# A change to a kernel

A Trainium2 kernel in raw Bass. Each change is traced through the code before it is run; then its result is given, and at the end why.

## The inputs

From the reference program:

~~~python
kernel_name = 'mk_seq_postln_d1_jaxref_r4_b4b142'
~~~

The reference program's inputs, by name, type and shape:

~~~text
L0_attn_x: float32 [1, 4096, 256]
L0_attn_norm_w: float32 [2, 256]
L0_attn_in_proj_w: float32 [2, 1024, 256]
L0_attn_conv_w: float32 [2, 512, 4]
L0_attn_conv_b: float32 [2, 512]
L0_attn_x_proj_w: float32 [2, 48, 512]
L0_attn_dt_w: float32 [2, 512, 16]
L0_attn_dt_b: float32 [2, 512]
L0_attn_A_log: float32 [2, 512, 16]
L0_attn_Dp: float32 [2, 512]
L0_attn_out_w: float32 [2, 256, 512]
L0_ffn_choice_w: float32 [8, 256]
L0_ffn_w1: float32 [8, 256, 512]
L0_ffn_w2: float32 [8, 512, 256]
~~~

## The kernel

This version passes the check below. Parts that the changes do not touch are left out, as marked.

~~~python
from contextlib import ExitStack
import concourse.bass as bass
from concourse import mybir
F32 = mybir.dt.float32
BF16 = mybir.dt.bfloat16
U32 = mybir.dt.uint32
ALU = mybir.AluOpType
ACT = mybir.ActivationFunctionType
AXX = mybir.AxisListType.X
P = 128
T = 4096
D = 256
DK = D // P
E = 512
ET = E // P
N = 16
R = 16
TAPS = 4
# ... lines 19 to 21 left out
TC = 256
NC = T // TC
GC = NL * NC
BT = 64
NB = TC // BT
TJ = TC // P
KV = BT + 64
HN = 8
NU = ET * NB
DBC = 96
# ... lines 32 to 38 stand in the diff
P_DTB = P_CB + ET
P_DP = P_DTB + ET
P_ALL = P_DP + ET
NX = 8
CAP = T * 2 // NX
F = 512
FK = F // P
TT = T // P
CG = CAP // P
# ... lines 48 to 54 left out
def take_waits(eng, waited):
    eng.sem_inc(waited, 1)
# ... lines 57 to 59 left out
def unit(u):
    return divmod(u, NB)
# ... lines 62 to 75 left out
def build_mamba(nc, ins, seq):
    with ExitStack() as ctx:
        def sb(name, shape, dt=F32):
            return ctx.enter_context(nc.sbuf_tensor(name, shape, dt))
# ... lines 80 to 82 left out
            return ctx.enter_context(nc.semaphore(name))
        c_dram = nc.dram_tensor("c_rows", [2, NB, N, BT], F32, kind="Internal").ap()
        w_in = sb("w_in", [P, DK, 2 * E])
        w_out = sb("w_out", [P, ET, D])
        w_xp = sb("w_xp", [P, ET, DBC])
        w_dt = sb("w_dt", [DBC, E])
        prm = [sb(f"prm{l}", [P, P_ALL]) for l in range(NL)]
# ... lines 90 to 96 stand in the diff
        x_in = sb("x_in", [P, TJ, D])
        xnT = [sb(f"xnT{q}", [P, DK, TC]) for q in range(2)]
        tmp1 = sb("tmp1", [P, ET * TC])
        t1 = tmp1[:, :].rearrange("p (e t) -> p e t", e=ET)
        tmp3 = sb("tmp3", [P, ET * (TC + TAPS - 1)])
        xb = tmp3[:, :].rearrange("p (e t) -> p e t", e=ET)
        t3 = tmp3[:, 0:ET * TC].rearrange("p (e t) -> p e t", e=ET)
        eps_col = sb("eps_col", [P, 1])
        one_col = sb("one_col", [P, 1])
        halo = sb("halo", [P, ET, TAPS - 1])
        xc = [sb(f"xc{q}", [P, ET, TC]) for q in range(2)]
        sz = [sb(f"sz{q}", [P, ET, TC]) for q in range(2)]
        dl = [sb(f"dl{q}", [P, ET, TC]) for q in range(2)]
        dbc = sb("dbc", [DBC, TC])
        mv = [[sb(f"mv{q}{b}", [KV, N, BT]) for b in range(NB)] for q in range(2)]
        ut = [[sb(f"ut{q}{b}", [KV, E]) for b in range(NB)] for q in range(2)]
        da = [sb(f"da{e}", [P, NB, N, BT]) for e in range(ET)]
        a0 = [sb(f"a0{e}", [P, NB, N]) for e in range(ET)]
        cb = sb("cb", [P, NB, N * BT])
        skip = sb("skip", [P, ET, P])
        wdiag = sb("wdiag", [P, ET, TAPS, P])
        first = sb("first", [P, ET, N])
        hlast = sb("hlast", [P, ET, N])
        y = [sb(f"y{q}", [P, ET, TC]) for q in range(2)]
        xo = sb("xo", [P, TJ, D])
        pv = [ps(f"pv{s}", [P, N, BT]) for s in range(2)]
        pp = [ps(f"pp{s}", [P, 2, TC]) for s in range(2)]
        flat = [t[:].rearrange("p e t -> p (e t)") for t in pp]
        pY = ps("pY", [P, 512])
        pD = ps("pD", [P, 512])
        s = {n: sem("s_" + n) for n in (
            "x_copied", "const_loaded", "ident_loaded", "carry_loaded", "w_x_loaded", "w_z_loaded", "w_xp_loaded",
            "w_out_loaded", "rate_loaded", "ln_ssq_done", "rstd_done", "rate", "zeroed", "x_loaded",
            "xn_done", "halo_done", "proj_done", "proj_read", "ut_zeroed",
            "xc_done", "exp_neg_done", "one_plus_done", "correction_done", "ln_done", "sum_done",
            "dl_done", "u_done", "bT_done", "moving_done", "c_stored", "exp_done", "a0_copied",
# ... lines 133 to 139 stand in the diff
            def steady(eng, start):
                with eng.Fori(0, (NC - 4) // 2) as i:
                    for j in range(2):
                        main(2 * i + (start + j), start + j)
            def run(eng):
                prologue()
                front(0, 0)
                for c in (0, 1):
                    main(c, c)
                steady(eng, 2)
                for c in range(NC - 2, NC + 2):
                    main(c, c)
                steady(eng, NC + 2)
                for c in (GC - 2, GC - 1):
                    main(c, c)
                post(GC - 1, GC - 1)
            return run
        AHEAD = {"own": 0, "front": 1, "pre": 2, "back": -1, "late": -2}
        def there(kind, c):
            return 0 <= c + AHEAD[kind] <= GC - 1
        def starts_layer(c):
            return c % NC == 0
        def slots(items, g, c):
            table = {}
            for slot, kind, f in items:
# ... lines 165 to 169 left out
        def _(sp):
            def start_x(c):
                sp.dma_start(x_in[:], ins["x"][c * TC:(c + 1) * TC, :].rearrange(
# ... lines 173 to 182 left out
            def load_x(g, c):
                if c:
                    sp.wait_ge(s["proj_done"], job_xt(g - 1, c - 1) + 1)
                    take_waits(sp, s["waited_sp"])
                if c <= NC:
                    sp.wait_ge(s["x_copied"], 16)
                if c >= NC:
                    sp.wait_ge(s["xo_stored"], 16 * (g - (NC - 1)))
                    take_waits(sp, s["waited_sp"])
                sp.dma_start(x_in[:], seq[bass.ds(g * TC, TC), :].rearrange(
                    "(j p) d -> p j d", p=P)).then_inc(s["x_loaded"], 16)
            def store_c(g, c):
                q = c % 2
                sp.wait_ge(s["proj_read"], job_xp(g) + 1)
                take_waits(sp, s["waited_sp"])
                sp.dma_start(c_dram[q].rearrange("b n t -> n b t"),
                             dbc[C_ROW:C_ROW + N, :].rearrange("n (b t) -> n b t", b=NB)
                             ).then_inc(s["c_stored"], 16)
            def load_c(g, c):
                q = c % 2
                sp.wait_ge(s["c_stored"], 16 * g + 16)
                take_waits(sp, s["waited_sp"])
                for b in range(NB):
                    if c:
                        sp.wait_ge(s["p_done"], NU * (g - 1) + (ET - 1) * NB + b + 1)
                        take_waits(sp, s["waited_sp"])
                    sp.dma_start(cb[:, b, :], c_dram[q, b].rearrange("n t -> (n t)")
                                 .partition_broadcast(P)).then_inc(cb_loaded[b], 16)
            def load_xo(g, c):
                if c:
                    sp.wait_ge(s["xo_stored"], 16 * g)
                    take_waits(sp, s["waited_sp"])
                else:
                    sp.wait_ge(s["x_copied"], 16)
                sp.dma_start(xo[:], seq[bass.ds(g * TC, TC), :].rearrange(
                    "(j p) d -> p j d", p=P)).then_inc(s["xo_loaded"], 16)
            def store_xo(g, c):
                sp.wait_ge(s["xo_done"], g + 1)
                take_waits(sp, s["waited_sp"])
                sp.dma_start(seq[bass.ds((g + NC) * TC, TC), :].rearrange(
                    "(j p) d -> p j d", p=P), xo[:]).then_inc(s["xo_stored"], 16)
            def prologue():
# ... lines 225 to 232 left out
            items = [("front", store_c),
                     ("late", store_xo),
                     ("pre2", load_x),
                     ("back", load_xo),
                     ("front", load_c)]
            def main(g, c):
# ... lines 239 to 241 left out
                for kind, f in items:
# ... lines 243 to 264 left out
            chunks(prologue, front, main, post)(sp)
            sp.wait_ge(s["xo_stored"], 16 * GC)
        @block.scalar
        def _(act):
            def prologue():
# ... lines 270 to 274 left out
            def set_diag(l):
                for e in range(ET):
                    for k in range(TAPS):
                        act.activation(wdiag[:, e, k, :], ident[:], ACT.Copy,
                                       scale=prm[l][:, P_CW + e * TAPS + k:P_CW + e * TAPS + k + 1]
                                       ).then_inc(s["diag_set"], 1)
            def set_skip(l):
                for e in range(ET):
                    act.activation(skip[:, e, :], ident[:], ACT.Copy,
# ... lines 284 to 293 left out
            def set_next_skip(g, c):
                if c == NC:
                    act.wait_ge(s["skip_done"], ET * NC)
# ... lines 297 to 303 left out
            def x_norm(g, c):
# ... lines 305 to 307 left out
                act.wait_ge(s["ln_ssq_done"], g + 1)
                act.activation(rstd[:], ln_ssq[:], ACT.Exp, scale=-0.5).then_inc(s["rstd_done"], 1)
                act.wait_ge(s["rstd_done"], g + 1)
                for j in range(TJ):
                    i = act.activation(x_in[:, j, :], x_in[:, j, :], ACT.Copy, scale=rstd[:, j:j + 1])
                i.then_inc(s["xn_done"], 1)
            def halo_front(g, c):
# ... lines 315 to 322 stand in the diff
                slot = job_xt(0, c) % 2
                if c >= 2:
                    act.wait_ge(s["proj_done"], job_z(g - 2, c - 2, 1) + 1)
                act.wait_ge(s["proj_done"], j + 1)
                for k in range(DK):
                    i = act.activation(xnT[q][:, k, :], pp[slot][:, k, :], ACT.Copy,
                                       scale=prm[c // NC][:, P_NORM + k:P_NORM + k + 1])
                i.then_inc(s["proj_read"], 1)
            def xb_copy(i):
                def f(g, c):
                    slot = job_x(0, c, i) % 2
                    act.wait_ge(s["proj_done"], job_x(g, c, i) + 1)
                    act.activation(xb[:, 2 * i:2 * i + 2, TAPS - 1:TAPS - 1 + TC], pp[slot][:], ACT.Copy
                                   ).then_inc(s["proj_read"], 1)
                return f
            def z_silu(i):
                def f(g, c):
                    q, slot = c % 2, job_z(0, c, i) % 2
                    if i == 0 and c >= 2:
                        act.wait_ge(s["gate_done"], ET * (g - 1))
                    act.wait_ge(s["proj_done"], job_z(g, c, i) + 1)
                    act.activation(sz[q][:, 2 * i:2 * i + 2, :], pp[slot][:], ACT.Silu
                                   ).then_inc(s["proj_read"], 1)
                return f
            def halo_keep(g, c):
                act.wait_ge(s["proj_read"], job_x(g, c, 1) + 1)
                act.wait_ge(s["halo_done"], g + 1)
                act.activation(halo[:], xb[:, :, TC:TC + TAPS - 1], ACT.Copy).then_inc(s["halo_set"], 1)
            def conv_out(i):
                def f(g, c):
                    slot = job_conv(0, c, i) % 2
                    act.wait_ge(s["proj_done"], job_conv(g, c, i) + 1)
                    for e in range(2):
                        et = 2 * i + e
                        o = act.activation(t1[:, et, :], pp[slot][:, e, :], ACT.Identity,
                                           bias=prm[c // NC][:, P_CB + et:P_CB + et + 1])
                    o.then_inc(s["proj_read"], 1)
                return f
            def xc_silu(g, c):
# ... lines 362 to 369 stand in the diff
                act.wait_ge(s["proj_done"], job_xp(g) + 1)
                if c:
                    act.wait_ge(s["c_stored"], 16 * g)
                act.activation(dbc[:], flat[job_xp(0) % 2][0:DBC, 0:TC], ACT.Copy).then_inc(s["proj_read"], 1)
            def softplus_in(g, c):
                q = c % 2
                if c:
# ... lines 377 to 391 left out
            def softplus_ln(g, c):
# ... lines 393 to 395 left out
            def ut_copy(b):
                def f(g, c):
                    q, j = c % 2, job_u(0, c, b)
                    if b == 0 and c >= 2:
                        act.wait_ge(s["v_done"], NU * (g - 1))
                    act.wait_ge(s["proj_done"], job_u(g, c, b) + 1)
                    rows = BT if b == 0 and starts_layer(c) else BT + N
                    act.activation(ut[q][b][0:rows, :], flat[j % 2][0:rows, :], ACT.Copy
                                   ).then_inc(s["proj_read"], 1)
                return f
            def exps(et, n0, n1):
                def f(g, c):
                    q = c % 2
                    if n0 == 0:
                        act.wait_ge(s["dl_done"], g + 1)
                        if c:
                            act.wait_ge(s["nsum_done"], ET * (g - 1) + et + 1)
                    for n in range(n0, n1):
                        ins_ = act.activation(da[et][:, :, n, :], dl[q][:, et, :].rearrange(
                            "p (b t) -> p b t", b=NB), ACT.Exp, scale=rate[c // NC][:, et, n:n + 1])
                    if n1 == N:
                        ins_.then_inc(s["exp_done"], 1)
# ... lines 418 to 424 stand in the diff
                square(0, 0)
                act.wait_ge(s["ident_loaded"], 16 * (1 + NL))
                x_norm(0, 0)
                xnT_scale(0, 0)
                halo_front(0, 0)
                set_diag(0)
                for f in (xb_copy(0), xb_copy(1), halo_keep):
# ... lines 432 to 434 left out
                for f in (conv_out(0), conv_out(1), xc_silu, exp_ln, dbc_copy, softplus_in, set_rates,
                          softplus_ln):
                    f(0, 0)
                for b in range(NB):
                    exps(0, b * (N // NB), (b + 1) * (N // NB))(0, 0)
                    ut_copy(b)(0, 0)
# ... lines 441 to 486 stand in the diff
                pe.wait_ge(s["ident_loaded"], 16 * (1 + NL))
            def ring(job, first):
                if first > 1:
                    pe.wait_ge(s["proj_read"], job - 1)
                return first % 2
            def x_transpose(g, c):
# ... lines 493 to 506 left out
            def x_part(i):
                def f(g, c):
                    j = job_x(0, c, i)
                    slot = ring(job_x(g, c, i), j if c == 0 else 2 + j % 2)
                    if i == 0:
                        pe.wait_ge(s["proj_read"], job_xt(g, c) + 1)
                        if starts_layer(c):
                            pe.wait_ge(s["w_x_loaded"], 16 * (c // NC + 1))
                    project(slot, c % 2, 2 * i * P)
                return f
            def conv(et):
                def f(g, c):
                    i, e = divmod(et, 2)
                    slot = job_conv(0, c, i) % 2
                    if starts_layer(c):
                        pe.wait_ge(s["diag_set"], ET * TAPS * (c // NC) + TAPS * (et + 1))
                    if e == 0:
                        ring(job_conv(g, c, i), 2 + slot)
                        pe.wait_ge(s["halo_done"], g + 1)
                        pe.wait_ge(s["proj_read"], job_x(g, c, i) + 1)
                    for k in range(TAPS):
                        mm = pe.matmul(pp[slot][:, e, :], wdiag[:, et, k, :], xb[:, et, k:k + TC],
                                       start=(k == 0), stop=(k == TAPS - 1))
                    if e == 1:
                        mm.then_inc(s["proj_done"], 1)
                return f
            def z_part(i):
                def f(g, c):
                    if i == 0 and starts_layer(c):
                        pe.wait_ge(s["w_z_loaded"], 16 * (c // NC + 1))
                    slot = ring(job_z(g, c, i), job_z(0, c, i))
                    project(slot, c % 2, E + 2 * i * P)
                return f
            def x_proj(g, c):
# ... lines 541 to 544 left out
                for e in range(ET):
                    mm = pe.matmul(flat[slot][0:DBC, 0:TC], w_xp[:, e, :], xc[q][:, e, :],
# ... lines 547 to 557 left out
            def b_transpose(g, c):
# ... lines 559 to 561 left out
                take_waits(pe, s["waited_pe"])
                for b in range(NB):
# ... lines 564 to 566 left out
            def u_block(b):
                def f(g, c):
                    q, slot = c % 2, ring(job_u(g, c, b), job_u(0, c, b))
                    if b == 0:
                        pe.wait_ge(s["u_done"], g + 1)
                    else:
                        pe.wait_ge(s["moving_done"], NB * g + b)
                    take_waits(pe, s["waited_pe"])
                    for e in range(ET):
                        mm = pe.transpose(flat[slot][0:BT, e * P:(e + 1) * P], t1[:, e, b * BT:(b + 1) * BT],
                                          ident[:])
                    if b or not starts_layer(c):
                        from_q, from_b = (q, b - 1) if b else (1 - q, NB - 1)
                        pe.wait_ge(s["proj_read"], (job_u(g, c, b - 1) if b else job_u(g - 1, c - 1, NB - 1)) + 1)
                        mm = pe.matmul(flat[slot][BT:BT + N, :], mv[from_q][from_b][:, :, BT - 1],
                                       ut[from_q][from_b][:], start=True, stop=True)
                    mm.then_inc(s["proj_done"], 1)
                return f
            def v_unit(g, c, u):
                q = c % 2
                et, b = unit(u)
                if u == 0 and c == 0:
                    pe.wait_ge(s["carry_loaded"], 16 * (2 * NB))
                    pe.wait_ge(s["padded"], 2 * NB)
                if u == 0 and c == NC:
                    pe.wait_ge(s["ut_zeroed"], 1)
                if et == 0:
                    pe.wait_ge(s["proj_read"], job_u(g, c, b) + 1)
                    pe.wait_ge(s["moving_done"], NB * g + b + 1)
                for h in range(N // HN):
                    if c or u >= 2:
                        pe.wait_ge(s["scan_done"], 2 * NU * g + 2 * u - 3 + h)
                    mm = pe.matmul(pv[u % 2][:, h * HN:(h + 1) * HN, :], ut[q][b][:, et * P:(et + 1) * P],
                                   mv[q][b][:, h * HN:(h + 1) * HN, :], start=True, stop=True)
                mm.then_inc(s["v_done"], 1)
            def skip_term(et):
                def f(g, c):
                    if c or et:
# ... lines 605 to 616 stand in the diff
                    mm.then_inc(s["nsum_done"], 1)
                return f
            def out_proj(j):
                def f(g, c):
                    q = c % 2
                    if j == 0:
                        pe.wait_ge(s["gate_done"], ET * (g + 1))
                        if c == GC - 1:
                            pe.wait_ge(s["xo_done"], g)
                        else:
                            pe.wait_ge(s["moving_done"], NB * (g + (2 if c == GC - 2 else 3)))
                        if c == 0:
                            pe.wait_ge(s["w_out_loaded"], 16)
                    for e in range(ET):
                        mm = pe.matmul(pD[:, j * D:(j + 1) * D], y[q][:, e, j * P:(j + 1) * P],
                                       w_out[:, e, :], start=(e == 0), stop=(e == ET - 1))
                    if j == TJ - 1:
                        mm.then_inc(s["out_done"], 1)
                return f
            def front(g, c):
                for f in (x_transpose, x_part(0), x_part(1), conv(0), conv(1), conv(2), conv(3), x_proj, dt_proj,
                          b_transpose):
                    f(g, c)
                pe.wait_ge(s["carry_loaded"], 16 * (2 * NB))
                pe.wait_ge(s["padded"], 2 * NB)
                for b in range(NB):
                    u_block(b)(g, c)
# ... lines 644 to 670 stand in the diff
                     (15, "pre", conv(2))]
            def main(g, c):
                table = slots(items, g, c)
                for u in range(NU):
                    v_unit(g, c, u)
                    for f in table.get(u, []):
                        f()
# ... lines 678 to 685 stand in the diff
                n_sum(3)(g, c)
                for j in range(TJ):
                    out_proj(j)(g, c)
            chunks(prologue, front, main, post)(pe)
        @block.vector
        def _(dve):
            dve.memset(eps_col[:], EPS)
            dve.memset(one_col[:], 1.0)
            dve.memset(zcol[:], 0.0).then_inc(s["zeroed"], 1)
            def correction(g, c):
                dve.wait_ge(s["ln_done"], g + 1)
                dve.scalar_tensor_tensor(t3, t3, -1.0, t1, ALU.add, ALU.subtract
# ... lines 698 to 703 left out
            def step_input(g, c):
# ... lines 705 to 707 left out
                if c:
                    dve.wait_ge(s["proj_done"], job_u(g - 1, c - 1, NB - 1) + 1)
                dve.scalar_tensor_tensor(t1, dl[q][:], -U_FLOOR, xc[q][:], ALU.min, ALU.mult
                                         ).then_inc(s["u_done"], 1)
            def moving(b):
                def f(g, c):
                    q = c % 2
                    if b == 0:
                        dve.wait_ge(s["bT_done"], g + 1)
                        if c >= 2:
                            dve.wait_ge(s["v_done"], NU * (g - 1))
                    bT = pD[0:BT, b * DBC + B_ROW:b * DBC + B_ROW + N]
                    dve.tensor_tensor(mv[q][b][0:BT, :, :],
                                      tri[:].rearrange("p (o t) -> p o t", o=1).broadcast_to([BT, N, BT]),
                                      bT.rearrange("p (n o) -> p n o", o=1).broadcast_to([BT, N, BT]),
                                      ALU.mult).then_inc(s["moving_done"], 1)
                return f
            def scan_unit(g, c, u):
                et, b = unit(u)
                a = da[et][:, b, :, :].rearrange("p n t -> p (n t)")
                if b == 0:
                    dve.wait_ge(s["a_done"], ET * g + et + 1)
                    if c:
                        dve.wait_ge(s["h_done"], NU * (g - 1) + NB * (et + 1))
# ... lines 732 to 741 left out
                dve.tensor_tensor(v0, v0, first[:, et, :], ALU.add).then_inc(s["add_done"], 1)
# ... lines 743 to 745 left out
                for h in range(N // HN):
                    to = slice(h * half, (h + 1) * half)
                    dve.tensor_tensor_scan(a[:, to], a[:, to], v[:, to], 0.0,
                                           ALU.mult, ALU.add).then_inc(s["scan_done"], 1)
                dve.wait_ge(s["scan_done"], 2 * NU * g + 2 * u + 2)
                h_end = da[et][:, b, :, BT - 1]
                if b < NB - 1:
# ... lines 753 to 756 left out
            def gate(et):
                def f(g, c):
                    q = c % 2
                    dve.wait_ge(s["nsum_done"], ET * g + et + 1)
                    dve.wait_ge(s["proj_read"], job_z(g, c, 1) + 1)
                    if et == 0 and c >= 2:
                        dve.wait_ge(s["out_done"], g - 1)
                    dve.tensor_tensor(y[q][:, et, :], pY[:, 0:TC], sz[q][:, et, :], ALU.mult
                                      ).then_inc(s["gate_done"], 1)
                return f
            def residual(g, c):
                dve.wait_ge(s["out_done"], g + 1)
                dve.wait_ge(s["xo_loaded"], 16 * (g + 1))
                dve.tensor_tensor(xo[:], pD[:].rearrange("p (j d) -> p j d", j=TJ), xo[:], ALU.add
                                  ).then_inc(s["xo_done"], 1)
            def zero_carry(g, c):
                if c == NC - 1:
                    dve.wait_ge(s["v_done"], NU * (NC - 1))
                    dve.memset(ut[0][0][BT:KV, :], 0.0).then_inc(s["ut_zeroed"], 1)
            def front(g, c):
                dve.wait_ge(s["const_loaded"], 16)
                correction(g, c)
                step_size(g, c)
# ... lines 780 to 798 stand in the diff
                    for f in table.get(u, []):
# ... lines 800 to 805 stand in the diff
                residual(g, c)
            chunks(lambda: None, front, main, post)(dve)
        @block.gpsimd
        def _(pool):
            for q in range(2):
                for b in range(NB):
                    pool.dma_start(mv[q][b][BT:KV, :, :], ins["carry"]).then_inc(s["carry_loaded"], 16)
            for q in range(2):
                for b in range(NB):
                    pool.memset(ut[q][b][BT:KV, :], 0.0).then_inc(s["padded"], 1)
            pool.wait_ge(s["padded"], 2 * NB)
            pool.wait_ge(s["w_out_loaded"], 16)
            pool.dma_start(seq[0:T, :], ins["x"]).then_inc(s["x_copied"], 16)
            def step_size(g, c):
                q = c % 2
                pool.wait_ge(s["exp_neg_done"], g + 1)
                pool.tensor_tensor(dl[q][:], dl[q][:], t1, ALU.add).then_inc(s["sum_done"], 1)
            def times_c(g, c, u):
                et, b = unit(u)
                h = da[et][:, b, :, :].rearrange("p n t -> p (n t)")
# ... lines 826 to 829 left out
                if b < NB - 1:
                    return
                pool.wait_ge(s["p_done"], NU * g + u + 1)
                if c or et:
                    pool.wait_ge(s["halves_added"], 16 * (ET * g + et))
                take_waits(pool, s["waited_pool"])
                to = da[et]
                pool.dma_start(to[:, :, 0:N // 2, :], to[:, :, N // 2:N, :], accum_op=ALU.add
                               ).then_inc(s["halves_added"], 16)
            def add_quarters(et):
                def f(g, c):
                    pool.wait_ge(s["halves_added"], 16 * (ET * g + et + 1))
                    if c or et:
                        pool.wait_ge(s["quarters_added"], 16 * (ET * g + et))
                    take_waits(pool, s["waited_pool"])
# ... lines 845 to 855 stand in the diff
                    for f in table.get(u, []):
# ... lines 857 to 863 stand in the diff
        def sb(name, shape, dt=F32):
            return ctx.enter_context(nc.sbuf_tensor(name, shape, dt))
        def ps(name, shape, dt=F32):
            return ctx.enter_context(nc.psum_tensor(name, shape, dt))
        def sem(name):
            return ctx.enter_context(nc.semaphore("m_" + name))
        table = nc.dram_tensor("x1_table", [T, D], F32, kind="Internal").ap()
# ... lines 871 to 914 left out
        gate = sb("gate", [P, NX, CG])
# ... lines 916 to 923 left out
        pY = [ps(f"pY{i}", [P, 2, D]) for i in range(2)]
# ... lines 925 to 928 left out
        names = (
            "const", "add", "stat", "aggr", "sqrt", "recip", "scaled", "x1", "x1_kept",
# ... lines 931 to 933 left out
            "out", "eps", "total_set", "waited_sp", "waited_pool")
# ... lines 935 to 943 left out
        def _(sp):
# ... lines 945 to 955 left out
            for e in range(2, NX):
                q = e % 2
                sp.wait_ge(s["y_ps"], CG // 2 * (e - 1))
                take_waits(sp, s["waited_sp"])
# ... lines 960 to 971 left out
        def _(act):
# ... lines 973 to 988 left out
            for k in range(NG):
# ... lines 990 to 992 left out
                for n in range(k * (GRP // 2), (k + 1) * (GRP // 2)):
# ... lines 994 to 996 left out
                    act.activation(xT[n % 2][:], pX[n % 2][:], ACT.Copy).then_inc(s["xT_sb"], 1)
# ... lines 998 to 1001 left out
            for e in range(NX):
                for j in range(CG // 2):
# ... lines 1004 to 1006 left out
                    act.activation(xeT[:, :, 2 * j * P:(2 * j + 2) * P],
                                   pX[j % 2][:].rearrange("p a k c -> p (a k c)").rearrange(
                                       "p (k c) -> p k c", k=DK), ACT.Copy).then_inc(s["xeT_sb"], 1)
# ... lines 1010 to 1024 left out
        def _(pe):
# ... lines 1026 to 1097 left out
            def result(e):
                q = e % 2
                for j in range(CG // 2):
# ... lines 1101 to 1106 left out
                    for a in range(2):
                        g = 2 * j + a
                        for f in range(FK):
                            mm = pe.matmul(pY[j % 2][:, a, :], hT[:, f, g * P:(g + 1) * P], w2[q][:, f, :],
# ... lines 1111 to 1123 left out
        def _(dve):
# ... lines 1125 to 1143 left out
            for k in range(NG):
                dve.wait_ge(x_in[k], 32)
                to = group(k)
                dve.tensor_tensor(xs[:, to, :], xs[:, to, :], x2s[:, to, :], ALU.add).then_inc(s["add"], 1)
                dve.wait_ge(s["add"], k + 1)
                scales(k)
            def over_e(v):
                return v.rearrange("p (t o) -> p t o", o=1).broadcast_to([P, TT, NX])
# ... lines 1152 to 1156 left out
            link(dve.tensor_reduce(rowsum[:], logit[:], AXX, ALU.add))
            link(dve.reciprocal(rowsum[:], rowsum[:]))
            link(dve.tensor_tensor(prob[:].rearrange("p e t -> p t e"), logit[:], over_e(rowsum[:]), ALU.mult))
            def per_e(v):
                return v.rearrange("p (e o) -> p e o", o=1).broadcast_to([P, NX, TT])
            dve.wait_ge(s["const"], 16 * 8)
            link(dve.memset(thr[:], 0))
            for i in range(ROUNDS):
                now, after = digit[i % 2], digit[1 - i % 2]
                link(dve.tensor_tensor(cand[:], thr[:].rearrange("p (o e) -> p o e", o=1)
                                       .broadcast_to([P, DIG, NX]), now[:], ALU.bitwise_or))
                link(dve.tensor_tensor(reach[:], prob[:].rearrange("p (o e) t -> p o e t", o=1)
                                       .broadcast_to([P, DIG, NX, TT]),
                                       cand[:].bitcast(F32).rearrange("p m (e o) -> p m e o", o=1)
                                       .broadcast_to([P, DIG, NX, TT]), ALU.is_ge))
                dve.tensor_reduce(cnt[:], reach[:], AXX, ALU.add).then_inc(s["cnt"], 1)
# ... lines 1173 to 1181 left out
            dve.tensor_reduce(cnt[:, 0, :], gt[:], AXX, ALU.add).then_inc(s["cnt"], 1)
            dve.wait_ge(s["tot"], ROUNDS + 1)
            link(dve.tensor_scalar(need[:], pN[:, 0:NX], -1.0, float(CAP), ALU.mult, ALU.add))
            def ranks(n):
                flat = rank[:].rearrange("p e t -> p (e t)")
                dve.wait_ge(s["ranked"], n + 1)
                link(dve.tensor_tensor_scan(flat, again[:].rearrange("p e t -> p (e t)"), pR[:, 1, :],
                                            0.0, ALU.mult, ALU.add))
                link(dve.tensor_tensor(flat, flat, pR[:, 1, :], ALU.subtract))
                link(dve.tensor_tensor(flat, flat, pR[:, 0, :], ALU.add))
# ... lines 1192 to 1194 left out
            dve.tensor_tensor(gt[:], gt[:], ge[:], ALU.add).then_inc(s["eq"], 1)
# ... lines 1196 to 1206 left out
            link(dve.scalar_tensor_tensor(rank[:], rank[:], float(-1 - FAR), gt[:], ALU.add, ALU.mult))
            link(dve.tensor_scalar(slot[:], rank[:], float(FAR), None, ALU.add))
            dve.tensor_single_scalar(slot_g[:], slot[:], 7, ALU.logical_shift_right)
            link(dve.tensor_single_scalar(slot_p[:], slot[:], P - 1, ALU.bitwise_and))
            def place_in_group(e):
                of = slice(e * TT, (e + 1) * TT)
                sg = slot_g[:, e, :].rearrange("p (t o) -> p t o", o=1).broadcast_to([P, TT, CG])
                link(dve.tensor_tensor(hot_g[:, of, :], iota[:, 0:CG].rearrange("p (o g) -> p o g", o=1)
                                       .broadcast_to([P, TT, CG]), sg, ALU.is_equal))
                dve.tensor_tensor(
                    hot_val[:, of], hot_g[:, of].rearrange("p c (g o) -> p c g o", o=1)
                    .broadcast_to([P, TT, CG, VALS]),
                    val[:, of].rearrange("p c (o v) -> p c o v", o=1).broadcast_to([P, TT, CG, VALS]),
                    ALU.mult).then_inc(s["grouped"], 1)
            def place_in_slot(e):
                if e >= 2:
                    dve.wait_ge(s["listed"], e - 1)
                dve.tensor_tensor(hot_p[e % 2][:], iota[:].rearrange("p (o c) -> p o c", o=1)
                                  .broadcast_to([P, TT, P]),
                                  slot_p[:, e, :].rearrange("p (t o) -> p t o", o=1)
                                  .broadcast_to([P, TT, P]), ALU.is_equal).then_inc(s["hot"], 1)
            def choose(e):
                dve.wait_ge(s["listed"], e + 1)
                link(dve.tensor_copy(lists[:, e].rearrange("p g v -> p (g v)"), pL[e % 2]))
                link(dve.scalar_tensor_tensor(token[:, e, :], lists[:, e, :, 0], float(P), lists[:, e, :, 1],
                                              ALU.mult, ALU.add))
                link(dve.tensor_tensor(gate[:, e, :], lists[:, e, :, 2], lists[:, e, :, 3], ALU.add))
                dve.tensor_tensor(gate[:, e, :], gate[:, e, :], lists[:, e, :, 4], ALU.add
                                  ).then_inc(s["chosen"], 1)
            def weigh(e):
# ... lines 1237 to 1240 left out
                for j in range(CG // 2):
                    dve.wait_ge(s["y_ps"], e * (CG // 2) + j + 1)
                    for a in range(2):
                        g = 2 * j + a
                        dve.tensor_scalar(oe[q][:, g, :], pY[j % 2][:, a, :], gate[:, e, g:g + 1], None,
# ... lines 1246 to 1269 left out
        def _(pool):
            pool.wait_ge(s["x1_kept"], 16 * NG)
            def gather(e):
# ... lines 1273 to 1276 left out
                take_waits(pool, s["waited_pool"])
# ... lines 1278 to 1280 left out
            def scatter(e):
# ... lines 1282 to 1285 left out
                for g in range(CG):
                    pool.wait_ge(s["gated"], e * CG + g + 1)
                    take_waits(pool, s["waited_pool"])
                    pool.indirect_dma_start(total, bass.IndirectOffsetOnAxis(
                        ap=token[:, e, g:g + 1], axis=0), oe[q][:, g, :], None,
                        compute_op=ALU.add).then_inc(s["added"], 16)
# ... lines 1292 to 1296 left out
def kernel(**inputs):
# ... lines 1298 to 1300 left out
    a = {k: np.asarray(v) for k, v in inputs.items()}
# ... lines 1302 to 1305 left out
    for to, part in ((0, 0), (B_ROW, R), (C_ROW, R + N)):
        w_xp[:, :, to:to + N] = x_proj[:, :, part:part + N]
    w_dt = np.zeros((NL, DBC, E), np.float32)
    w_dt[:, 0:R, :] = a["L0_attn_dt_w"].transpose(0, 2, 1)
    per_channel = [a["L0_attn_norm_w"].reshape(NL, DK, P).transpose(0, 2, 1),
                   a["L0_attn_conv_w"].reshape(NL, ET, P, TAPS).transpose(0, 2, 1, 3).reshape(NL, P, -1)]
# ... lines 1312 to 1315 left out
    carry = np.zeros((KV - BT, N, BT), np.float32)
    carry[np.arange(N), np.arange(N), :] = BETA ** (steps + 1.0)
# ... lines 1318 to 1322 left out
    arrays = {
# ... lines 1324 to 1329 left out
        "a_log": a["L0_attn_A_log"].reshape(NL, ET, P, N).transpose(0, 2, 1, 3),
# ... lines 1331 to 1335 left out
        "iota": np.broadcast_to(np.arange(P, dtype=np.float32), (P, P)),
        "place": place,
        "digit": np.broadcast_to(((np.arange(DIG, dtype=np.uint32) + 1) << (BITS - 2))[None, :, None],
# ... lines 1339 to 1344 left out
    arrays = {k: np.ascontiguousarray(v) for k, v in arrays.items()}
    nc = bacc.Bacc("TRN2", target_bir_lowering=False, num_devices=1)
    ins = {}
    for k, v in arrays.items():
# ... lines 1349 to 1353 left out
    r = run_bass_kernel_spmd(nc, [{"in_" + k: v for k, v in arrays.items()}], core_ids=[0])
    return r.results[0]["out"].reshape(1, T, D)
~~~

## The check

Each version is built for the chip and then run in the instruction-level simulator with its race detector on. The run must end, and the outputs must be finite and agree with the reference within bounds. A version can fail by a data race, a semaphore race, a deadlock, NaN or inf, wrong values, a read of memory that it has not written, or a refusal by the build. The simulator fills memory that was never written with NaN and refuses most reads of bytes that still belong to an earlier tile. The race detector takes semaphore waits and drains, with what follows from them, as order. Queue order serves between TensorE's matmuls and transposes, except in the row-tile case below; on another engine it does not order a compute instruction's write after an earlier compute instruction's read, whatever the distance. It also counts as data races, when nothing orders them, two engines on one PSUM bank and 32-partition quadrant, reads included; two matmuls from different row tiles of one tiling mode into one bank and quadrant; and two Pool instructions in which different Q7 cores both read or both write the same 16 partitions, the cores being counted from each operand's start partition. A wait on an engine's compute instruction covers its earlier compute instructions. Most reads of SBUF or PSUM bytes last written under another tensor's name are refused, padding included.

## Change 1, to the kernel above

~~~diff
--- before.py
+++ after.py
@@ -32,7 +32,7 @@
 B_ROW, C_ROW = 32, 64
 U_FLOOR = 2.0 ** -80
 JOBS = 14
-LEFT = 4
+LEFT = 2
 P_NORM = 0
 P_CW = P_NORM + DK
 P_CB = P_CW + ET * TAPS
@@ -90,7 +90,8 @@
         rate = [sb(f"rate{l}", [P, ET, N]) for l in range(NL)]
         ident = sb("ident", [P, P])
         tri = sb("tri", [BT, BT])
-        zcol = sb("zcol", [P, NB * N])
+        zcol = sb("zcol", [P, 1])
+        xk = sb("xk", [P, 2, TC])
         ssq = sb("ssq", [P, TJ])
         ln_ssq = sb("ln_ssq", [P, TJ])
         rstd = sb("rstd", [P, TJ])
@@ -133,7 +134,7 @@
             "a_done", "v_done", "first_done", "add_done", "scan_done", "h_done", "p_done",
             "nsum_done", "gate_done", "out_done", "xo_loaded", "xo_done", "xo_stored", "sq_done",
             "halo_set", "padded", "skip_set", "diag_set", "waited_sp", "waited_pe",
-            "waited_pool", "quarters_added", "halves_added", "skip_done")}
+            "waited_pool", "quarters_added", "halves_added", "eighths_added", "xk_done", "skip_done")}
         cb_loaded = [sem(f"cb_loaded{b}") for b in range(NB)]
         block = ctx.enter_context(nc.Block())
         def chunks(prologue, front, main, post):
@@ -315,8 +316,7 @@
                 if c:
                     act.wait_ge(s["dl_done"], g)
                     act.wait_ge(s["halo_set"], g)
-                from_ = zcol[:, 0:ET * (TAPS - 1)].rearrange(
-                    "p (e t) -> p e t", e=ET) if starts_layer(c) else halo[:]
+                from_ = zcol[:].rearrange("p (e t) -> p e t", e=1).broadcast_to([P, ET, TAPS - 1]) if starts_layer(c) else halo[:]
                 act.activation(xb[:, :, 0:TAPS - 1], from_, ACT.Copy).then_inc(s["halo_done"], 1)
             def xnT_scale(g, c):
                 q, j = c % 2, job_xt(g, c)
@@ -362,8 +362,13 @@
                 q = c % 2
                 act.wait_ge(s["proj_read"], job_conv(g, c, 1) + 1)
                 if c >= 2:
-                    act.wait_ge(s["skip_done"], ET * (g - 1))
+                    act.wait_ge(s["skip_done"], ET * (g - 1) - 2)
+                    act.wait_ge(s["xk_done"], g - 1)
                 act.activation(xc[q][:], t1, ACT.Silu).then_inc(s["xc_done"], 1)
+            def keep_xc(g, c):
+                if c:
+                    act.wait_ge(s["skip_done"], ET * g)
+                act.activation(xk[:], xc[c % 2][:, 2:4, :], ACT.Copy).then_inc(s["xk_done"], 1)
             def exp_ln(g, c):
                 load_exp_ln(nc, act)
             def dbc_copy(g, c):
@@ -418,7 +423,7 @@
                         act.wait_ge(s["exp_done"], ET * g + et + 1)
                         act.activation(a0[et][:], da[et][:, :, :, 0], ACT.Copy).then_inc(s["a0_copied"], 1)
                         act.wait_ge(s["a0_copied"], ET * g + et + 1)
-                        act.activation(da[et][:, :, :, 0], zcol[:].rearrange("p (b n) -> p b n", b=NB),
+                        act.activation(da[et][:, :, :, 0], zcol[:].rearrange("p (b n) -> p b n", b=1).broadcast_to([P, NB, N]),
                                        ACT.Copy).then_inc(s["a_done"], 1)
                 return f
             def front(g, c):
@@ -441,46 +446,43 @@
                 set_skip(0)
                 for f in (xnT_scale, halo_front, xb_copy(0), xb_copy(1), halo_keep, conv_out(0)):
                     f(1, 1)
-                exps(1, 0, N)(0, 0)
             items = [("front", conv_out(1)),
-                     ("own", exps(2, 0, 8)),
+                     ("own", exps(1, 0, N)),
                      ("own", z_silu(0)),
                      ("own", z_silu(1)),
                      ("pre", square),
+                     ("back", keep_xc),
                      ("front", xc_silu),
                      ("own", exp_ln),
-                     ("own", exps(2, 8, N)),
                      ("pre", x_norm),
+                     ("own", exps(2, 0, 8)),
                      ("front", dbc_copy),
                      ("front", softplus_in),
+                     ("own", exps(2, 8, N)),
+                     ("front", softplus_ln),
+                     ("pre", xnT_scale),
+                     ("own", exps(3, 0, 8)),
                      ("own", set_next_skip),
-                     ("own", exps(3, 0, 4)),
-                     ("front", softplus_ln),
-                     ("own", exps(3, 4, 8)),
-                     ("pre", xnT_scale),
-                     ("own", exps(3, 8, N)),
                      ("own", set_next_diag),
                      ("pre", halo_front),
                      ("pre", xb_copy(0)),
+                     ("own", exps(3, 8, N)),
+                     ("front", ut_copy(0)),
+                     ("front", ut_copy(1)),
                      ("front", exps(0, 0, 4)),
-                     ("front", ut_copy(0)),
-                     ("front", exps(0, 4, 8)),
-                     ("front", ut_copy(1)),
                      ("pre", xb_copy(1)),
                      ("pre", halo_keep),
-                     ("front", exps(0, 8, 12)),
                      ("front", ut_copy(2)),
-                     ("front", exps(0, 12, N)),
+                     ("front", exps(0, 4, 10)),
                      ("front", ut_copy(3)),
-                     ("front", exps(1, 0, 8)),
-                     ("pre", conv_out(0)),
-                     ("front", exps(1, 8, N))]
+                     ("front", exps(0, 10, N)),
+                     ("pre", conv_out(0))]
             def main(g, c):
                 for kind, f in items:
                     if there(kind, c):
                         d = AHEAD[kind]
                         f(g + d, c + d)
-            chunks(prologue, front, main, lambda g, c: None)(act)
+            chunks(prologue, front, main, keep_xc)(act)
         @block.tensor
         def _(pe):
             def prologue():
@@ -605,12 +607,15 @@
                         pe.wait_ge(s["gate_done"], ET * g + et)
                     if starts_layer(c):
                         pe.wait_ge(s["skip_set"], ET * (c // NC + 1))
-                    pe.matmul(pY[:, 0:TC], skip[:, et, :], xc[c % 2][:, et, :], start=True, stop=False
+                    if et >= 2:
+                        pe.wait_ge(s["xk_done"], g + 1)
+                    of = xk[:, et - 2, :] if et >= 2 else xc[c % 2][:, et, :]
+                    pe.matmul(pY[:, 0:TC], skip[:, et, :], of, start=True, stop=False
                               ).then_inc(s["skip_done"], 1)
                 return f
             def n_sum(et):
                 def f(g, c):
-                    pe.wait_ge(s["quarters_added"], 16 * (ET * g + et + 1))
+                    pe.wait_ge(s["eighths_added"], 16 * (ET * g + et + 1))
                     for n in range(LEFT):
                         mm = pe.matmul(pY[:, 0:TC], ident[:], da[et][:, :, n, :], start=False,
                                        stop=(n == LEFT - 1))
@@ -644,27 +649,27 @@
                 for f in (x_transpose, x_part(0), x_part(1), conv(0), conv(1), conv(2)):
                     f(g + 1, 1)
             items = [(0, "front", conv(3)),
-                     (1, "back", skip_term(2)),
-                     (1, "back", n_sum(2)),
+                     (0, "back", skip_term(1)),
+                     (0, "back", n_sum(1)),
                      (2, "own", z_part(0)),
-                     (2, "back", skip_term(3)),
                      (3, "own", z_part(1)),
+                     (4, "back", skip_term(2)),
+                     (4, "back", n_sum(2)),
                      (4, "late", out_proj(0)),
                      (5, "late", out_proj(1)),
                      (5, "front", x_proj),
                      (6, "front", dt_proj),
-                     (7, "back", n_sum(3)),
                      (7, "front", b_transpose),
                      (8, "pre", x_transpose),
-                     (9, "own", skip_term(0)),
-                     (9, "own", n_sum(0)),
+                     (8, "back", skip_term(3)),
+                     (8, "back", n_sum(3)),
                      (10, "pre", x_part(0)),
                      (11, "front", u_block(0)),
                      (12, "front", u_block(1)),
-                     (12, "pre", x_part(1)),
+                     (12, "own", skip_term(0)),
+                     (12, "own", n_sum(0)),
+                     (13, "pre", x_part(1)),
                      (13, "front", u_block(2)),
-                     (13, "own", skip_term(1)),
-                     (13, "own", n_sum(1)),
                      (14, "front", u_block(3)),
                      (14, "pre", conv(0)),
                      (15, "pre", conv(1)),
@@ -678,8 +683,9 @@
                 if c == NC + 1:
                     pe.wait_ge(s["w_out_loaded"], 32)
             def post(g, c):
-                skip_term(2)(g, c)
-                n_sum(2)(g, c)
+                for et in (1, 2):
+                    skip_term(et)(g, c)
+                    n_sum(et)(g, c)
                 for j in range(TJ):
                     out_proj(j)(g - 1, c - 1)
                 skip_term(3)(g, c)
@@ -780,19 +786,19 @@
                 step_input(g, c)
                 for b in range(NB):
                     moving(b)(g, c)
-            items = [(2, "back", gate(2)),
+            items = [(1, "back", gate(1)),
                      (3, "own", zero_carry),
+                     (5, "back", gate(2)),
                      (6, "late", residual),
                      (7, "front", moving(0)),
-                     (8, "back", gate(3)),
                      (8, "front", correction),
                      (9, "front", step_size),
+                     (9, "back", gate(3)),
                      (10, "front", step_input),
-                     (10, "own", gate(0)),
                      (11, "front", moving(1)),
                      (12, "front", moving(2)),
                      (13, "front", moving(3)),
-                     (14, "own", gate(1))]
+                     (13, "own", gate(0))]
             def main(g, c):
                 table = slots(items, g, c)
                 for u in range(NU):
@@ -800,6 +806,7 @@
                         f()
                     scan_unit(g, c, u)
             def post(g, c):
+                gate(1)(g, c)
                 gate(2)(g, c)
                 residual(g - 1, c - 1)
                 gate(3)(g, c)
@@ -845,11 +852,24 @@
                     pool.dma_start(da[et][:, :, 0:N // 4, :], da[et][:, :, N // 4:N // 2, :], accum_op=ALU.add
                                    ).then_inc(s["quarters_added"], 16)
                 return f
-            items = [(2, "back", add_quarters(3)),
-                     (6, "own", add_quarters(0)),
+            def add_eighths(et):
+                def f(g, c):
+                    pool.wait_ge(s["quarters_added"], 16 * (ET * g + et + 1))
+                    if c or et:
+                        pool.wait_ge(s["eighths_added"], 16 * (ET * g + et))
+                    take_waits(pool, s["waited_pool"])
+                    pool.dma_start(da[et][:, :, 0:N // 8, :], da[et][:, :, N // 8:N // 4, :], accum_op=ALU.add
+                                   ).then_inc(s["eighths_added"], 16)
+                return f
+            items = [(1, "back", add_eighths(2)),
+                     (3, "back", add_quarters(3)),
+                     (5, "back", add_eighths(3)),
+                     (7, "own", add_quarters(0)),
                      (7, "front", step_size),
-                     (10, "own", add_quarters(1)),
-                     (14, "own", add_quarters(2))]
+                     (9, "own", add_eighths(0)),
+                     (11, "own", add_quarters(1)),
+                     (13, "own", add_eighths(1)),
+                     (15, "own", add_quarters(2))]
             def main(g, c):
                 table = slots(items, g, c)
                 for u in range(NU):
@@ -857,7 +877,9 @@
                         f()
                     times_c(g, c, u)
             def post(g, c):
+                add_eighths(2)(g, c)
                 add_quarters(3)(g, c)
+                add_eighths(3)(g, c)
             chunks(lambda: None, step_size, main, post)(pool)
 def build_experts(nc, ins, x0, x2, out):
     with ExitStack() as ctx:
~~~

### Trace

1. The diff, hunk by hunk.
 - `LEFT` 4 to 2: `n_sum` reads `da[et][:, :, 0:2, :]`.
 - `zcol` becomes [P, 1]; new `xk` [P, 2, 256] F32.
 - Semaphores `eighths_added` and `xk_done` are added.
 - `halo_front` and `exps` read `zcol` by broadcast.
 - `xc_silu` waits change; new `keep_xc` copies `xc[:, 2:4]` to `xk`.
 - ACT: `exps(1)` leaves the front, the items are reordered, `keep_xc` becomes the post.
 - PE: `skip_term` reads `xk` for et 2 and 3; `n_sum` waits on `eighths_added`; items and post change.
 - DVE: the gates move, and post gains `gate(1)`.
 - Pool: `add_eighths`, new slots, longer post.

2. Space. Before, in bytes per partition: weights 15872, prm and rate 752 (two layers), ident and tri 768, zcol 256, three statistics 24, x_in 2048, xnT 4096, tmp1 4096, tmp3 4144, two columns 8, halo 48, xc, sz and dl 24576, dbc 1024, mv 32768, ut 16384, da 65536, a0 1024, cb 16384, skip 2048, wdiag 8192, first and hlast 512, y 8192, xo 2048. The sum is 210800. The change adds 2048 and removes 252, giving 212596. The Trainium skill's SBUF page leaves about 208 KiB, which is 212992. What is left also covers rounding small tensors to 32 bytes (about 204). It fits narrowly, and builder constants are not printed.

3. `zcol`. Is the broadcast legal? [P,1] becomes [P,1,1], then [P,4,3] or [P,4,16]; dim 0 still steps one row and later steps are 0. The output `da[et][:, :, :, 0]` is [P,4,16], so shapes agree. The memset with `zeroed` still writes the column. Printed readers are only these two.

4. Eighths arithmetic. Quarters add n 4..7 into 0..3; eighths add 2..3 into 0..1; `n_sum` adds n = 0, 1. All sixteen states are counted once. Could the eighth overtake the quarter? `add_eighths` waits `quarters_added` ≥ 16*(ET*g+et+1), the full count the DMA page requires. Its own predecessor is waited by `16 * (ET * g + et)`, so two increments on one semaphore never overlap. Issue order is et 2, 3 (back), 0, 1 (own), which is counter order.

5. Pool slots, middle trip c=5. Slot 1: eighths(2) of chunk 4, whose quarters came at slot 15 of main(4). Slot 3: quarters(3) of 4, halves issued after unit 15. Slot 5: eighths(3). Slot 7: quarters(0) of 5, halves after unit 3. Slot 9: eighths(0). Slot 11: quarters(1), halves after unit 7. Slot 13: eighths(1). Slot 15: quarters(2), halves after unit 11. Each producer precedes its wait. For c=0 the back items are dropped by `there`.

6. `xk`. Who writes it before the first read? At main(1), `keep_xc(0,0)` makes `xk_done` 1; PE slot 4 runs `skip_term(2)` of chunk 0 and waits for 1. Can the next copy overwrite it early? `keep_xc(c-1)` waits `skip_done` ≥ ET*(c-1), which includes skip 3 of chunk c-2, issued at slot 8 of main(c-1). Its source `xc` was written on ACT two mains earlier; ACT's later `dbc_copy` waits on `x_proj`'s `proj_done`, and that product consumes `xc`. The wait at the head of `x_proj` is in lines left out.

7. `xc_silu` for chunk g overwrites chunk g-2's buffer. Readers are skip 0 and 1, `keep_xc`, `x_proj` and DVE `step_input`. `ET*(g-1)-2` is ET*(g-2)+2, exactly skips 0 and 1. `xk_done` ≥ g-1 covers the copy of g-2. For `step_input`, PE waited `u_done` in `u_block(0)` before that skip, so the order follows. At main(1), g=2: the waits are 2 and 1; PE slot 0 gives skip(1) of chunk 0, and `keep_xc` stands earlier in the ACT list.

8. Ring order. `proj_read` is a counter, so ACT reads must keep job order. PE: conv(3), z0, z1, x_proj, dt, xt, x0, u0, u1, x1, u2, u3, conv(0). `x_part(1)` at slot 13 is listed ahead of `u_block(2)`, so this is unchanged. ACT: conv_out(1), z0, z1, dbc, softplus, xnT, xb0, ut0, ut1, xb1, ut2, ut3, conv_out(0). The same.

9. Deadlock, main(5), first half. ACT `exps(1)` needs `nsum_done` for et 1 of chunk 4: PE slot 0, which needs gate(0) and eighths(1) from main(4). DVE gate(1) at slot 1 follows that. Scan 4 then has its `a_done`. `z_silu(1)` needs PE slot 3, whose v unit needs scan 1. PE slot 4 needs gate(1), `keep_xc` and eighths(2); none waits on PE slot 4. `xc_silu` then releases `x_proj` at slot 5. gate(2) at DVE slot 5 follows PE slot 4.

10. Second half. `exps(2)` needs n_sum(2) at PE slot 4. DVE slot 8 `correction` needs `softplus_ln`, behind `dbc_copy` and `softplus_in`, which need PE slots 5 and 6; those need scans 3 and 4. `exps(3,0,8)` needs n_sum(3) at PE slot 8, which needs gate(2) and eighths(3), both from slot 5. `halo_front` needs `dl_done` from DVE slot 9, where `step_size` precedes gate(3). `exps(3,8,N)` needs `xb_copy(0)` from PE slot 10, which needs scan 8, fed by `exps(2)`. Scan 12 is then free. `exps(0)` needs n_sum(0) at PE slot 12, after `u_block(1)`, which needs `ut_copy(0)`; that copy precedes `exps(0)` in ACT's list. DVE gate(0) at slot 13 needs the same n_sum. PE conv(2) at slot 15 needs `xb_copy(1)`, behind `exps(0,0,4)`, already released. No cycle.

11. Layer turn, c=16. `set_next_skip` waits `skip_done` 64: skip(3) of chunk 15 at PE slot 8. PE waits `skip_set` only at slot 12. ACT gets there through `exps(3,0,8)`, which that same slot 8 releases. It closes.

12. `pY` sequence: each skip waits the preceding gate, `ET * g + et`, and each gate waits its n_sum, so PE and DVE never share the bank unordered. `y` and `sz` keep their `out_done` and `gate_done` waits. `exps` overwrites `da[et]` after `nsum_done`, which implies eighths, quarters and halves have landed.

13. Activation tables: `exps(1)` now comes before `z_silu`, while exp/ln is still active; `x_norm` follows `exp_ln`. Nothing new needs another set.

14. Post, chunk 31. ACT copies `xk` after skips 0..123; PE runs et 1 and 2, out_proj of 30, then et 3. DVE gates 1, 2, residual, 3. Pool supplies eighths(2), quarters(3), eighths(3). The orders fit.

15. Forecast: no fault is found in the printed lines. The riskiest new access is the rewrite of `xc` while chunk g-2 may still be read, closed by `ET * (g - 1) - 2` together with `xk_done` ≥ g-1. The remaining doubt is the narrow SBUF margin and the lines left out.

Verdict before the run: it passes the check (chance of passing: 83 in 100).

### Result

The version passed the check. It also gave the right result on a Trainium2 chip.

## Why change 1 passed

A near version deadlocked:

~~~text
DeadlockException: Deadlock detected!
simulate(): machine quiescent with 40 timeline(s) still parked — deadlock:
  core 0 I-3165: parked on SemWait { wait: SyncWait { sync_type: semaphore, id: 119, ant_name: Some("s_xc_done"), wait_mode: sem_ge_imm, wait_value: Some(3), wait_reg: None }, receive_overhead_ns: 29 }
  core 0 I-6109: parked on SemWait { wait: SyncWait { sync_type: semaphore, id: 133, ant_name: Some("s_v_done"), wait_mode: sem_ge_imm, wait_value: Some(23), wait_reg: None }, receive_overhead_ns: 7 }
[cut]
~~~

From that version to this one (the hunks that bear on the fault; 6 others are left out):

~~~diff
--- before.py
+++ after.py
@@ -363,6 +363,11 @@
                 act.wait_ge(s["proj_read"], job_conv(g, c, 1) + 1)
                 if c >= 2:
-                    act.wait_ge(s["skip_done"], ET * (g - 1))
+                    act.wait_ge(s["skip_done"], ET * (g - 1) - 2)
+                    act.wait_ge(s["xk_done"], g - 1)
                 act.activation(xc[q][:], t1, ACT.Silu).then_inc(s["xc_done"], 1)
+            def keep_xc(g, c):
+                if c:
+                    act.wait_ge(s["skip_done"], ET * g)
+                act.activation(xk[:], xc[c % 2][:, 2:4, :], ACT.Copy).then_inc(s["xk_done"], 1)
             def exp_ln(g, c):
                 load_exp_ln(nc, act)
@@ -447,4 +452,5 @@
                      ("own", z_silu(1)),
                      ("pre", square),
+                     ("back", keep_xc),
                      ("front", xc_silu),
                      ("own", exp_ln),
@@ -602,5 +608,8 @@
                     if starts_layer(c):
                         pe.wait_ge(s["skip_set"], ET * (c // NC + 1))
-                    pe.matmul(pY[:, 0:TC], skip[:, et, :], xc[c % 2][:, et, :], start=True, stop=False
+                    if et >= 2:
+                        pe.wait_ge(s["xk_done"], g + 1)
+                    of = xk[:, et - 2, :] if et >= 2 else xc[c % 2][:, et, :]
+                    pe.matmul(pY[:, 0:TC], skip[:, et, :], of, start=True, stop=False
                               ).then_inc(s["skip_done"], 1)
                 return f
~~~

The easiest place to break was the wait of `xc_silu` before it overwrites the `xc` buffer of chunk g-2. In `main(c)` the front chunk is c+1, so g-2 is the "back" chunk c-1, and the new PE list puts its `skip_term(3)` at slot 8, behind the front `x_proj` at slot 5. The passing version waits `ET * (g - 1) - 2`, only skips 0 and 1 of g-2. Skips 2 and 3 read `xk`, whose copy is covered by `xk_done` ≥ g-1.

The near version kept `act.wait_ge(s["skip_done"], ET * (g - 1))`. In `main(1)`, g=2, ACT then needs 4 skips, and the fourth is `skip_term(3)` of chunk 0. PE cannot reach it before `x_proj` of chunk 2, which needs `xc_done` 3 (likely; the head of `x_proj` is not printed). The message shows a wait for `xc_done` 3. The wait for `v_done` 23 fits: 16 from chunk 0 plus units 0 to 5 make 22, and unit 6 stands behind PE's slot 5.

The rule comes from the code: each engine takes its list in order, so a wait must not need an increment placed behind its own result. Whether the later place of `set_next_skip` was needed too is not run.

The trace in hindsight. Steps 7 and 9 decided it: "exactly skips 0 and 1" for `xc`, then "xc_silu then releases `x_proj` at slot 5". Recounted, the 212596 bytes, the wait values 2 and 1 at g=2, the 64 of step 11 and the 123 of step 14 hold. Steps 2, 6, 7 and 10 leaned on left-out lines: the builder's space limit, the head of `x_proj`, `softplus_in` and `b_transpose`. The pass settles the doubt about SBUF space, and the checked run found no race or deadlock. The trace did not spell out that the old full wait would have closed a cycle with slot 8.

To carry over. When a reader of a double buffer is moved later in one engine's list, check that the wait guarding the buffer's reuse does not need that reader while the reader stands behind work that needs the reuse. If a copy takes over the late reads, check both the reduced count and the wait on the copy.
